# A change to a kernel

A Trainium2 kernel in raw Bass. Each change is traced through the code before it is run; then its result is given, and at the end why.

## The inputs

From the reference program:

~~~python
kernel_name = 'mk_conv_preact_d2_conv_nchw32_21909f'
_drawn_inputs = setup_inputs
def setup_inputs(seed: int = 0):
    np.random.seed(seed)
    _w = jnp.asarray
    def _rec_inputs():
        import jax
        import jax.numpy as jnp
        _gk = jax.random.key(seed)
        x = -0.000125 + 0.9999 * jax.random.normal(jax.random.fold_in(_gk, 1), (16, 32, 256, 256), jnp.float32)
        return x
    x = _rec_inputs()
    def _L0_conv_setup():
        import jax, jax.numpy as jnp
        import numpy as np
        MODES1 = 16
        MODES2 = 16
        key = jax.random.key(seed)
        k1, k2, k3 = jax.random.split(key, 3)
        B, Cin, Cout, H, W = (16, 32, 32, 256, 256)
        scale = (1.0 / (Cin * Cout)) ** 0.5
        x = jax.random.normal(k1, (B, Cin, H, W), dtype=jnp.float32)
        w_real = jax.random.normal(k2, (Cin, Cout, MODES1, MODES2), dtype=jnp.float32) * scale
        w_imag = jax.random.normal(k3, (Cin, Cout, MODES1, MODES2), dtype=jnp.float32) * scale
        return {'x': x, 'w_real': w_real, 'w_imag': w_imag}
    _L0_conv_all = _L0_conv_setup()
    _L0_conv_in = {k: v for k, v in _L0_conv_all.items() if k in ('w_real', 'w_imag', )}
    del _L0_conv_all
    def _L1_conv_setup():
        import jax, jax.numpy as jnp
        import numpy as np
        key = jax.random.key(seed)
        k1, k2, k3 = jax.random.split(key, 3)
        x = jax.random.normal(k1, (8, 32, 128, 128), dtype=jnp.float32)
        weight = jax.random.normal(k2, (32, 32, 3, 3), dtype=jnp.float32)
        bias = jax.random.normal(k3, (32,), dtype=jnp.float32)
        return {'x': x, 'weight': weight, 'bias': bias, 'stride': 1, 'padding': 1}
    _L1_conv_all = _L1_conv_setup()
    _L1_conv_in = {k: v for k, v in _L1_conv_all.items() if k in ('weight', 'bias', )}
    del _L1_conv_all
    return {
        "x": x,
        "L0_conv_w_real": _L0_conv_in["w_real"],
        "L0_conv_w_imag": _L0_conv_in["w_imag"],
        "L1_conv_weight": _L1_conv_in["weight"],
        "L1_conv_bias": _L1_conv_in["bias"],
    }
def setup_inputs(seed=0):
    import zlib
    import numpy as np
    out = dict(_drawn_inputs(seed))
    spreads = {}
    factors = {'L0_conv_w_real': 8.0, 'L0_conv_w_imag': 8.0, 'L1_conv_weight': 4.816}
    for name, (base, spread) in spreads.items():
        noise = np.random.default_rng([zlib.crc32(name.encode()), seed]).standard_normal(out[name].shape)
        drawn = base * np.exp(spread * noise) if base else spread * noise
        out[name] = jnp.asarray(drawn.astype(out[name].dtype))
    for name, factor in factors.items():
        out[name] = (out[name] * factor).astype(out[name].dtype)
    return out
~~~

## The kernel

This version passes the check below. Parts that the changes do not touch are left out, as marked.

~~~python
import concourse.bass as bass
from concourse import mybir
from contextlib import ExitStack
B, C, H, W = 16, 32, 256, 256
N = H * W
M = 16
P = 128
EPS = 1e-5
K3 = 3
FFT = 512
CUT = (FFT - H) // 2
OUTW = H + K3 - 1 - CUT
NBLK = 33
COL0 = W - 4 * NBLK
# ... lines 15 to 22 left out
def bass_spectral_then_conv(nc: bass.Bass, x, w_real, w_imag, conv_w, conv_b,
# ... lines 24 to 27 left out
    with ctx:
# ... lines 29 to 32 left out
        img = [sb(f"img{k}", [P, 2, C, W], f32) for k in range(2)]
# ... lines 34 to 50 left out
        half = sb("half", [P, 3, 512], f32)
        edge = sb("edge", [2, 2, 9 * P], f32)
        gn = sb("gn", [P, 2, NBLK, OUTW], f16)
        prod_sum = sb("prod_sum", [32, 2, C], f32)
        junk = sb("junk", [P, 3 * C], f32)
        edge_out = sb("edge_out", [NBLK, 2, P], f32)
# ... lines 57 to 63 left out
        ident = sb("ident", [P, P], f32)
# ... lines 65 to 71 left out
        sc = sb("sc", [P, 32], f32)
        bank = [ctx.enter_context(nc.psum_tensor(f"bank{k}", [P, 512], f32)) for k in range(8)]
        wflat = gn[:, :, :, :].rearrange("p a b c -> p (a b c)").bitcast(f32)[:, 0:2 * 2048]\
            .rearrange("p (r f) -> p r f", r=2)
        edge_rows = bank[2][:, 128:128 + 2 * NBLK]
        MAXES, NU0, RNU0, NU1, RNU1, ALPHA, BETA, NUV, NUV2, NUM, BIAS_CD = range(11)
        MU, MS, MUSQ, VAR, VE, RS, XS, DC, DOX, DOO, U0, SIG, A0, A1, A2, GS, GB, ROOT, ROOT2 = range(19)
        def col(t, k, n=1):
            return t[:, k:k + n]
# ... lines 81 to 129 left out
        packed = sem("packed")
        corner_mm = sem("corner_mm")
        edge_turned = sem("edge_turned")
        z_ready = sem("z_ready")
        g_hi = sem("g_hi")
        g_lo = sem("g_lo")
        edge_mm = sem("edge_mm")
        edge_sb = sem("edge_sb")
        edge_back = [sem(f"edge_back{k}") for k in range(2)]
        edge_added = sem("edge_added")
        edge_done = sem("edge_done")
# ... lines 141 to 148 left out
        PIECES = [(u, j) for u in range(9) for j in range(4 * u, min(4 * u + 5, NBLK))]
# ... lines 150 to 153 left out
        def pieces_in(slot):
            return PIECES[sum(SLOTS[:slot]):sum(SLOTS[:slot + 1])]
        def banks_ending_in(slot):
            return [u for u, j in pieces_in(slot) if j == min(4 * u + 4, NBLK - 1)]
        def conv_ps(u):
            return bank[4 + u % 2]
        EDGE_J = [(0, 8), (8, 16), (16, 24), (24, NBLK)]
        CORNER = [(4 * k, min(4 * k + 4, NBLK)) for k in range(9)]
        QS = (3, 2, 0, 1)
        xr = x.rearrange("b (q c) (t p) w -> b t q p c w", q=4, t=2)
        outr = out.rearrange("b (q c) (t p) w -> b t q p c w", q=4, t=2)
        LAST = samples - 1
        PAIRS = (samples - 2) // 2
        def over_samples(eng, step):
            step(0, 0, 0)
            if PAIRS:
                with eng.Fori(0, PAIRS) as p:
# ... lines 171 to 184 stand in the diff
            for ri, w in enumerate((w_real, w_imag)):
                sp.dma_start(wflat[:, ri, :], w.rearrange("i (a o) m n -> (i a) (o m n)", a=4))\
                    .then_inc(weights_in, 16)
            sp.dma_start(shared[0:C, 0:288].rearrange("c (o k) -> c o k", k=9),
                         conv_w.rearrange("o c a b -> c o (a b)")).then_inc(weights_in, 16)
            sp.dma_start(nu[0:C, BIAS_CD:BIAS_CD + 1], conv_b.rearrange("(c a) -> c a", a=1)).then_inc(weights_in, 16)
            for dst, src in ((cf, cf_d), (lt, l_d), (cst, cst_d), (et, e_d), (ident, ident_d), (rep, rep_d),
                             (mask2, m2_d), (mask_g, mg_d), (dw_is, dw_d), (sel, sel_d)):
                sp.dma_start(dst[:], src).then_inc(tables_in, 16)
            for s in range(4):
                for ri, w in enumerate((w_real, w_imag)):
                    sp.dma_start(img[1][32 * s:32 * s + 32, ri].rearrange("p c w -> p (c w)"),
                                 w.rearrange("i o m n -> i (o m n)")).then_inc(slot_in[s], 16)
            for q in QS:
                for t in range(2):
                    sp.dma_start(img[0][:, t, 8 * q:8 * q + 8, :], xr[0, t, q]).then_inc(loaded[0][q], 16)
            sp.wait_ge(weights_done, 1)
            for q in QS:
                for t in range(2):
                    sp.dma_start(img[1][:, t, 8 * q:8 * q + 8, :], xr[1, t, q]).then_inc(loaded[1][q], 16)
            def turn_over(n, k, load):
                def send(t, q, first=0):
                    sp.dma_start(outr[n - 1, t, q, first:P], img[1 - k][first:P, t, 8 * q:8 * q + 8, :])\
                        .then_inc(stored[t][q], 16)
                def fetch(t, q):
                    sp.dma_start(img[1 - k][:, t, 8 * q:8 * q + 8, :], xr[n + 1, t, q]).then_inc(loaded[1 - k][q], 16)
                sp.wait_ge(x1_low, 16 * n)
                for q in QS:
                    send(1, q, OUTW - CUT)
                sp.wait_ge(edge_done, n)
                sp.dma_start(out[n - 1, :, CUT:OUTW, :].rearrange("c h w -> h c w"), img[1 - k][0:OUTW - CUT, 1])\
# ... lines 216 to 235 left out
            turn_over(LAST, 1, False)
            turn_over(samples, 0, False)
            for t in range(2):
                for q in range(4):
                    sp.wait_ge(stored[t][q], 16 * samples)
            sp.wait_ge(edge_stored, 16 * samples)
        @block.tensor
        def _(pe):
            def setup():
                pe.wait_ge(tables_in, 160)
                pe.wait_ge(peak_col, 2)
                nc.tensor.matmul(bank[0][0:1, 0:P], col(sc, 0), ident[:, :], start=True, stop=True)
                nc.tensor.matmul(bank[0][0:1, P:2 * P], col(sc, 1), ident[:, :], start=True, stop=True).then_inc(peak_row, 1)
                pe.wait_ge(ones_set, 1)
                pe.wait_ge(peak_got, 1)
                nc.tensor.matmul(bank[1][:, 0:2], ones[0:1, :], sc[0:1, 2:4], start=True, stop=True).then_inc(peak_all, 1)
                nc.tensor.matmul(bank[2][:, 0:288], rep[:, :], shared[0:C, 0:288], start=True, stop=True)
# ... lines 253 to 259 stand in the diff
                    for k, (r, a, gh, wh) in enumerate(terms):
                        nc.tensor.matmul(bank[6][0:NBLK, i * P:i * P + 64], gn[:, gh, :, r],
                                         wconv[:, wh, a, 4 * C:6 * C], start=(k == 0), stop=False, skip_group_check=True)
                        last = nc.tensor.matmul(bank[6][0:NBLK - 1, i * P:i * P + P], gn[:, gh, 1:NBLK, r],
                                                wconv[:, wh, a, 0:4 * C], start=False, stop=(k == len(terms) - 1),
# ... lines 265 to 272 stand in the diff
                hi = TAPW if j < 4 * u + 4 else 4
                at = (j - 1 - 4 * u + (1 if lo else 0)) * P
                jobs = [(a, gh, wh) for gh, wh in ((0, 0), (0, 1), (1, 0)) for a in range(K3)]
                ends = j == min(4 * u + 4, NBLK - 1)
                for k, (a, gh, wh) in enumerate(jobs):
                    last = nc.tensor.matmul(conv_ps(u)[:, at:at + (hi - lo) * C], gn[:, gh, j, 2 - a:2 - a + P],
                                            wconv[:, wh, a, lo * C:hi * C], start=(j == 4 * u and k == 0),
# ... lines 280 to 297 stand in the diff
                                                start=True, stop=True)
                last.then_inc(edge_turned, 1)
            def conv_slot(n, slot):
                for u, j in pieces_in(slot):
                    if (u, j) == (5, 20):
                        pe.wait_ge(s2_read, n + 2)
                    conv_piece(n, u, j)
            def step(n, use, k):
                prev = n - 1
                has_prev = not isinstance(n, int) or n > 0
                if has_prev:
                    pe.wait_ge(t_lo, 16 * n)
                for i, q in enumerate(QS):
                    pe.wait_ge(loaded[k][q], 32 * (use + 1))
                    if i > 0 or has_prev:
                        pe.wait_ge(cols_sb, 4 * n + i)
                    for t in range(2):
                        for j in range(4):
                            last = nc.tensor.matmul(
# ... lines 317 to 323 stand in the diff
                        pe.wait_ge(turn_sb, 4 * n + i)
                    for e in range(2):
                        for h in range(2):
# ... lines 327 to 338 stand in the diff
                    for k4 in range(4):
                        ab, h = k4 // 2, k4 % 2
                        last = nc.tensor.matmul(bank[3][:, 32 * g:32 * g + 96],
                                                turned[:, h, 16 * ab + 4 * g:16 * ab + 4 * g + 4, :],
# ... lines 343 to 349 stand in the diff
                for m in range(M):
                    terms = [(ri, wh, xh) for wh, xh in ((0, 0), (0, 1), (1, 0)) for ri in range(2)]
                    for t, (ri, wh, xh) in enumerate(terms):
                        rhs = xdiag[:, 2 * m + xh].rearrange("p s (g e) -> p (s g) e", e=3)[:, :, ri:ri + 2]
                        last = nc.tensor.matmul(bank[3][:, 32 * m:32 * m + 32], wmix[:, wh, ri, m, :], rhs,
# ... lines 355 to 360 stand in the diff
                    for s in range(4):
                        last = nc.tensor.transpose(bank[ri][:, P * s:P * s + P],
                                                   obroad[:, 4 * ri + s].rearrange("p c f -> p (c f)"), ident[:, :])
                last.then_inc(oturn_mm, 1)
                for g in range(4):
                    last = nc.tensor.transpose(bank[7][0:32, P * g:P * g + P], xnorm[:, g], ident[:, :])
                last.then_inc(xturn_mm, 1)
                if has_prev:
                    conv_slot(prev, 2)
                pe.wait_ge(ostat_ready, n + 1)
                def over_w(r):
                    if r == 1:
                        pe.wait_ge(ospec_ready, n + 1)
                    for o in range(2):
                        for c in range(4):
                            last = nc.tensor.matmul(bank[r % 2][32 * c:32 * c + 32, o * W:o * W + W],
                                                    ostat[:, 2 * r + o, :], cst[:, :], start=True, stop=True)
                    last.then_inc(t_mm, 1)
                over_w(0)
                over_w(1)
                for r in range(16):
                    pe.wait_ge(t_lo, 16 * n + r + 1)
                    if r == 0 and has_prev:
# ... lines 384 to 387 left out
                        if r == 1 and t == 1:
                            pe.wait_ge(xt_read, n + 1)
                        nc.tensor.matmul(bank[2 + 4 * (r % 2) + t][:, :], et[:, t, :], trow[r % 2], start=True, stop=True)\
                            .then_inc(s_mm, 1)
                    if r < 14:
                        over_w(r + 2)
                    if r + 3 == S2_SLOT:
                        pe.wait_ge(prods_ready, n + 1)
                        if has_prev:
                            pe.wait_ge(conv_added, 9 * prev + 4)
                        nc.tensor.matmul(bank[5][:, 0:2 * C], ones[0:32, :], prod_sum[:, :, :], start=True, stop=True)
                        nc.tensor.matmul(bank[5][:, 2 * C:3 * C], sel[:, 0:P], ospec[:, 0:C], start=True, stop=True)\
                            .then_inc(s2_mm, 1)
                    if has_prev:
                        conv_slot(prev, 3 + r)
            setup()
# ... lines 404 to 413 stand in the diff
                conv_piece(LAST, u, j)
        @block.scalar
        def _(act):
            def edge_out_copy(n):
                act.wait_ge(edge_mm, n + 1)
                src = bank[6][:, 0:2 * P].rearrange("p (i f) -> p i f", i=2)
                nc.scalar.activation(edge_out[0:32, :, :], src[0:32], ACT.Copy, scale=nu[0:32, BETA:BETA + 1])
                nc.scalar.activation(edge_out[32:33, :, 0:64], src[32:33, :, 0:64], ACT.Copy,
                                     scale=nu[32:33, BETA:BETA + 1]).then_inc(edge_sb, 1)
                act.wait_ge(edge_sb, n + 1)
            def edge_out_send(n, first):
                for q in (first, first + 1):
                    j0, j1 = EDGE_J[q]
                    if q >= 2:
                        act.wait_ge(edge_added, 3 * n + q - 1)
                    for i in range(2):
                        act.dma_start(edge[i:i + 1, q % 2, 0:P * (j1 - j0)].rearrange("p (j f) -> p j f", f=P),
                                      edge_out[j0:j1, i, :]).then_inc(edge_back[q % 2], 16)
            act.wait_ge(nu_set, 1)
            for s in range(4):
                act.wait_ge(slot_in[s], 32)
                rows = slice(32 * s, 32 * s + 32)
                for ri in range(2):
# ... lines 437 to 466 stand in the diff
                    pack(n - 1, 1 - k, 0)
                    pack(n - 1, 1 - k, 1)
                for i, q in enumerate(QS):
                    act.wait_ge(cols_mm, 4 * n + i + 1)
                    if i >= 2:
                        act.wait_ge(turn_mm, 4 * n + i - 1)
                    elif has_prev:
# ... lines 474 to 481 stand in the diff
                    dst = turned[:, :, :, 8 * q:8 * q + 8].rearrange("p h m c -> p h c m")
# ... lines 483 to 497 stand in the diff
                for s in range(4):
# ... lines 499 to 507 stand in the diff
                    src = bank[3][rows, :].rearrange("p (n s g e) -> p g s n e", n=M, s=4, g=4)[:, g]
                    nc.scalar.activation(opair[rows, 1], src, ACT.Copy).then_inc(act_step, 1)
                act.wait_ge(act_step, 6 * n + 4)
                pairs = opair[:, :, :, :, :].rearrange("p r s n e -> p r (s n) e")
                nc.scalar.activation(pairs[:, 0, :, 0], pairs[:, 1, :, 1], ACT.Copy).then_inc(act_step, 1)
                nc.scalar.activation(pairs[:, 0, :, 1], pairs[:, 1, :, 0], ACT.Copy, scale=-1.0).then_inc(act_step, 1)
                act.wait_ge(act_step, 6 * n + 6)
# ... lines 515 to 521 stand in the diff
                    nc.scalar.activation(dst, bank[ri][:, :].rearrange("p (s g o) -> p s g o", s=4, g=4),
                                         ACT.Copy, scale=O_DOWN).then_inc(ostat_hi, 1)
                nc.scalar.activation(ospec, bank[1][0:32, :], ACT.Copy).then_inc(ospec_ready, 1)
                def rows_hi(r):
                    act.wait_ge(t_mm, 16 * n + r + 1)
                    nc.scalar.activation(trow[r % 2], bank[r % 2][:, :], ACT.Copy, scale=T_DOWN).then_inc(t_hi, 1)
                rows_hi(0)
                for r in range(16):
                    if r < 15:
                        rows_hi(r + 1)
                    act.wait_ge(s_mm, 32 * n + 2 * r + 2)
                    if r >= 2:
# ... lines 534 to 539 stand in the diff
                if has_prev:
                    act.wait_ge(edge_done, n)
# ... lines 542 to 551 stand in the diff
        @block.gpsimd
        def _(pool):
            nc.gpsimd.memset(xdiag[:, :, :, :], 0.0).then_inc(cleared, 1)
            nc.gpsimd.memset(edge_out[:, :, :], 0.0).then_inc(cleared, 1)
            nc.gpsimd.memset(bias_rows[:, :], 0.0).then_inc(cleared, 1)
            pool.wait_ge(cleared, 3)
# ... lines 558 to 576 stand in the diff
                    pool.wait_ge(s_copied, 16 * n + r + 1)
# ... lines 578 to 584 stand in the diff
        def _(dve):
            nc.vector.memset(ones[:, :], 1.0).then_inc(ones_set, 1)
            count = [0]
            def link(ins):
                count[0] += 1
                ins.then_inc(dve_setup, 1)
                dve.wait_ge(dve_setup, count[0])
            def setup():
                dve.wait_ge(weights_in, 64)
                nc.vector.tensor_reduce(col(sc, 4), wflat.rearrange("p r f -> p (r f)"), AX.X, ALU.max).then_inc(dve_setup, 1)
                nc.vector.tensor_reduce(col(sc, 5), wflat.rearrange("p r f -> p (r f)"), AX.X, ALU.min).then_inc(dve_setup, 1)
                nc.vector.memset(col(sc, 6, 4), 0.0).then_inc(dve_setup, 1)
                count[0] += 3
                dve.wait_ge(dve_setup, 3)
                link(nc.vector.tensor_reduce(sc[0:C, 6:7], shared[0:C, 0:288], AX.X, ALU.max))
                link(nc.vector.tensor_reduce(sc[0:C, 7:8], shared[0:C, 0:288], AX.X, ALU.min))
                link(nc.vector.tensor_reduce(sc[0:C, 8:9], nu[0:C, BIAS_CD:BIAS_CD + 1], AX.X, ALU.max))
# ... lines 602 to 627 left out
                for d in range(4):
                    for a in range(K3):
                        part = wide[:, a, d * C:(d + 3) * C]
                        link(nc.vector.scalar_tensor_tensor(part, taps[:, a].rearrange("p b o -> p (b o)"),
                                                            col(dw_is, d), part, ALU.mult, ALU.add))
                link(nc.vector.tensor_copy(wconv[:, 0], wide))
                nc.vector.tensor_tensor(wconv[:, 1], wide, wconv[:, 0], ALU.subtract).then_inc(wconv_set, 1)
                dve.wait_ge(bias_in, 64)
                link(nc.vector.tensor_scalar(bias_rows[:, :], bias_rows[:, :], col(nu, RNU0), 2.0 ** 9 / W_UP, ALU.mult, ALU.mult))
                link(nc.vector.tensor_copy(bias_half[:, :], bias_rows[:, :]))
                link(nc.vector.tensor_tensor(bias_half[64:P, :], bias_rows[64:P, :], bias_half[64:P, :], ALU.subtract))
                for s in range(4):
                    rows = slice(32 * s, 32 * s + 32)
                    for ri in range(2):
                        dve.wait_ge(mix_hi, 2 * s + ri + 1)
                        for g in range(4):
                            src = img[1][rows, ri].rearrange("p c w -> p (c w)")\
                                .rearrange("p (o g s n) -> p g s n o", o=C, g=4, s=4)[:, g, s]
                            hi, lo = (wmix[rows, h, ri].rearrange("p n (g o) -> p g n o", g=4)[:, g] for h in range(2))
                            last = nc.vector.scalar_tensor_tensor(lo, src, nu[rows, RNU0:RNU0 + 1], hi, ALU.mult, ALU.subtract)
                last.then_inc(weights_done, 1)
                dve.wait_ge(cleared, 3)
# ... lines 650 to 660 stand in the diff
                def conv_adds(slot):
                    if has_prev:
                        for u in banks_ending_in(slot):
                            conv_add(n - 1, 1 - k, u)
                def then(ins):
                    at[0] += 1
                    ins.then_inc(dve_step, 1)
                    dve.wait_ge(dve_step, STEPS * n + at[0])
                def rsqrt(to, v, asked, root):
                    dve.wait_ge(asked, n + 1)
                    dve.wait_ge(root, n + 1)
                    then(nc.vector.reciprocal(col(sc, to), col(sc, ROOT)))
                    then(nc.vector.tensor_tensor(col(sc, ROOT2), col(sc, to), col(sc, to), ALU.mult))
                    then(nc.vector.tensor_tensor(col(sc, ROOT2), col(sc, ROOT2), col(sc, v), ALU.mult))
                    then(nc.vector.tensor_scalar(col(sc, ROOT2), col(sc, ROOT2), -0.5, 1.5, ALU.mult, ALU.add))
                    then(nc.vector.tensor_tensor(col(sc, to), col(sc, to), col(sc, ROOT2), ALU.mult))
                for i, q in enumerate(QS):
                    dve.wait_ge(loaded[k][q], 32 * (use + 1))
                    for c in range(8 * q, 8 * q + 8):
                        last = nc.vector.bn_stats(stats[:, c, :], img[k][:, :, c, :])
                then(last)
                mean, var = stats[:, :, 1:5:3], stats[:, :, 2:6:3]
                then(nc.vector.tensor_tensor(meansq[:, :, :], mean, mean, ALU.mult))
                if has_prev:
                    dve.wait_ge(sums_mm, n)
                nc.vector.tensor_copy(moments[:, 0], mean)
                nc.vector.scalar_tensor_tensor(moments[:, 1], var, 1.0 / 256, meansq[:, :, :], ALU.mult, ALU.add)\
# ... lines 688 to 690 left out
                for kind, to in ((0, MU), (1, MS)):
                    then(nc.vector.tensor_tensor_reduce(
                        out=meansq[:, :, :].rearrange("p c e -> p (c e)"), in0=bank[2][:, 64 * kind:64 * kind + 64],
                        in1=mask2[:, :, :].rearrange("p c e -> p (c e)"), scale=1.0, scalar=0.0,
                        op0=ALU.mult, op1=ALU.add, accum_out=col(sc, to)))
                then(nc.vector.tensor_tensor(col(sc, MUSQ), col(sc, MU), col(sc, MU), ALU.mult))
                then(nc.vector.tensor_tensor(col(sc, VAR), col(sc, MS), col(sc, MUSQ), ALU.subtract))
                nc.vector.tensor_scalar(col(sc, VE), col(sc, VAR), 0.0, EPS, ALU.max, ALU.add).then_inc(var_ready, 1)
# ... lines 699 to 702 left out
                if has_prev:
                    dve.wait_ge(xturn_mm, n)
                    dve.wait_ge(xdiag_ready, 4 * n)
                nc.vector.tensor_scalar(xnorm[:, :, :, :].rearrange("p g n e -> p (g n e)"), bank[3][:, 0:P],
                                        col(sc, XS), None, ALU.mult).then_inc(spec_read, 1)
                dve.wait_ge(spec_read, n + 1)
                then(nc.vector.tensor_tensor(xnorm[0:32, 0, 0, 1:2], xnorm[0:32, 0, 0, 1:2], sc[0:32, DC:DC + 1], ALU.add))
                xn = xnorm[:, :, :, :].rearrange("p g n e -> p n g e")
                then(nc.vector.tensor_copy(xtri[:, :, 0, :, 0:2], xn))
                then(nc.vector.tensor_tensor(xtri[:, :, 1, :, 0:2], xn, xtri[:, :, 0, :, 0:2], ALU.subtract))
                tri = xtri[:, :, :, :, :].rearrange("p n h g e -> p (n h g) e")
                nc.vector.tensor_scalar(tri[:, :, 2], tri[:, :, 0], -1.0, None, ALU.mult).then_inc(xtri_ready, 1)
                conv_adds(0)
                conv_adds(1)
                for ri in range(2):
                    dve.wait_ge(ostat_hi, 2 * n + ri + 1)
                    for s in range(4):
                        lo = ostat[64:P, :, :].rearrange("p o (g r s) -> p r s g o", g=4, r=2)[:, ri, s]
                        src = bank[ri][64:P, P * s:P * s + P].rearrange("p (g o) -> p g o", g=4)
# ... lines 722 to 727 stand in the diff
                for s in range(4):
                    last = nc.vector.tensor_tensor(prod_ox[:, P * s:P * s + P].rearrange("p (g c) -> p g c", g=4), xt[:, s],
                                                   ospec[:, P * s:P * s + P].rearrange("p (g c) -> p g c", g=4), ALU.mult)
                last.then_inc(xt_read, 1)
                def s2():
                    def step_done(ins):
                        at[0] += 1
                        ins.then_inc(dve_step, 1)
                    def previous_step():
                        dve.wait_ge(dve_step, STEPS * n + at[0])
                    step_done(nc.vector.tensor_tensor(prod_oo, ospec, ospec, ALU.mult))
                    yield
                    previous_step()
                    step_done(nc.vector.tensor_scalar(prod_oo[:, 0:C], prod_oo[:, 0:C], sel[:, P:P + 1], None, ALU.mult))
                    dve.wait_ge(xt_read, n + 1)
                    nc.vector.tensor_reduce(prod_sum[:, 0, :], prod_ox.rearrange("p (k c) -> p c k", c=C), AX.X, ALU.add)
                    yield
                    previous_step()
                    nc.vector.tensor_reduce(prod_sum[:, 1, :], prod_oo.rearrange("p (k c) -> p c k", c=C), AX.X, ALU.add)\
# ... lines 747 to 750 left out
                    for i, to in enumerate((DOX, DOO, U0)):
                        step_done(nc.vector.tensor_tensor_reduce(
                            out=junk[:, i * C:i * C + C], in0=bank[5][:, C * i:C * i + C], in1=mask_g[:, :],
                            scale=1.0, scalar=0.0, op0=ALU.mult, op1=ALU.add, accum_out=col(sc, to)))
# ... lines 755 to 759 left out
                    nc.vector.scalar_tensor_tensor(col(sc, A2), col(sc, U0), col(nu, NUM), col(sc, MU), ALU.mult, ALU.add)
# ... lines 761 to 763 left out
                    nc.vector.scalar_tensor_tensor(col(sc, A0), col(sc, A0), col(nu, NUV), col(sc, VAR), ALU.mult, ALU.add)
                    nc.vector.tensor_tensor(col(sc, A2), col(sc, A2), col(nu, BIAS_CD), ALU.add)
# ... lines 766 to 768 left out
                    step_done(nc.vector.scalar_tensor_tensor(col(sc, A0), col(sc, A1), col(nu, NUV2), col(sc, A0),
                                                             ALU.mult, ALU.add))
                    yield
                    previous_step()
                    nc.vector.tensor_scalar(col(sc, A0), col(sc, A0), 0.0, EPS, ALU.max, ALU.add).then_inc(var1_ready, 1)
# ... lines 774 to 787 left out
                    step_done(nc.vector.tensor_scalar(t, t, -0.5, 1.5, ALU.mult, ALU.add))
# ... lines 789 to 793 left out
                    step_done(nc.vector.tensor_scalar(col(sc, GS), y, G_UP, None, ALU.mult))
                    yield
                    previous_step()
                    nc.vector.scalar_tensor_tensor(col(sc, GB), col(sc, A2), -1.0, col(sc, GS), ALU.mult, ALU.mult)\
                        .then_inc(znorm_scalars, 1)
                def add_x(r):
                    dve.wait_ge(s_mm, 32 * n + 2 * r + 1)
                    part = img[k][:, 0, 2 * r:2 * r + 2, :].rearrange("p c w -> p (c w)")
                    nc.vector.scalar_tensor_tensor(part, bank[2 + 4 * (r % 2)][:, :], col(nu, ALPHA), part, ALU.mult, ALU.add)\
                        .then_inc(x1_up, 1)
                def rows_lo(r):
                    dve.wait_ge(t_hi, 16 * n + r + 1)
                    lo = trow[r % 2][64:P, :]
                    nc.vector.scalar_tensor_tensor(lo, bank[r % 2][64:P, :], T_DOWN, lo, ALU.mult, ALU.subtract).then_inc(t_lo, 1)
                rows_lo(0)
                rest = s2()
                for r in range(16):
                    next(rest, None)
                    if r < 15:
                        rows_lo(r + 1)
                    next(rest, None)
                    add_x(r)
                    conv_adds(2 + r)
                assert next(rest, "over") == "over"
                conv_adds(18)
                assert at[0] == STEPS, at[0]
# ... lines 820 to 825 stand in the diff
DVE_STEPS = 30
def _tables():
    import numpy as np
    p = np.arange(P)
    m = np.arange(M)
    def halves(a):
        hi = a.astype(np.float16)
        return hi, (a - hi).astype(np.float16)
    h = np.arange(2)[None, :, None] * P + p[:, None, None]
    ang = 2 * np.pi * (h * m % H) / H
    cf = np.concatenate([np.cos(ang), np.sin(ang)], -1).astype(np.float32)
    ang = 2 * np.pi * (h * m % W) / W
    lt = np.zeros((P, 4, 96), np.float32)
    for half in range(2):
        c, s = np.cos(ang[:, half]), np.sin(ang[:, half])
        lt[:, half, 0:32:2], lt[:, half, 1:32:2] = -s, c
        lt[:, 2 + half, 0:32:2], lt[:, 2 + half, 1:32:2] = -c, -s
# ... lines 843 to 862 left out
    return {"cf": cf, "lt": lt, "cst": cst, "et": et, "ident": np.eye(P, dtype=np.float32),
# ... lines 864 to 881 left out
~~~

## The check

Each version is built for the chip and then run in the instruction-level simulator with its race detector on. The run must end, and the outputs must be finite and agree with the reference within bounds. A version can fail by a data race, a semaphore race, a deadlock, NaN or inf, wrong values, a read of memory that it has not written, or a refusal by the build. The simulator fills memory that was never written with NaN and refuses most reads of bytes that still belong to an earlier tile.

## Change 1, to the kernel above

~~~diff
--- before.py
+++ after.py
@@ -171,14 +171,21 @@
                     step(2 * p + 1, p, 1)
                     step(2 * p + 2, p + 1, 0)
             step(LAST, LAST // 2, 1)
-        def corner(v, part):
-            if v < 9:
-                j0, j1 = CORNER[v]
+        def edge_chunk(k, q):
+            w0, w1 = 4 * EDGE_J[q][0], min(4 * EDGE_J[q][1], OUTW)
+            return img[k][0:2, 1, :, w0:w1], edge[0:2, q % 2, 0:C * (w1 - w0)].rearrange("p (w o) -> p o w", o=C)
+        EDGE = 6
+        TURNS = 10
+        def group(s):
+            return s if s < EDGE else s - 1
+        def corner(s, part):
+            if s != EDGE:
+                j0, j1 = CORNER[group(s)]
                 w = P * (j1 - j0)
-                return half[:, v % 3, 0:w], w, gn[:, part, j0:j1, 2:OUTW]
-            return half[:, v % 3, 0:2 * NBLK], 2 * NBLK, gn[:, part, :, 0:2]
-        def corner_in(z, v):
-            return z.rearrange("p (j h) -> p j h", h=P) if v < 9 else z.rearrange("p (j r) -> p j r", r=2)
+                return half[:, s % 3, 0:w], w, gn[:, part, j0:j1, 2:OUTW]
+            return half[:, s % 3, 0:2 * NBLK], 2 * NBLK, gn[:, part, :, 0:2]
+        def corner_in(z, s):
+            return z.rearrange("p (j h) -> p j h", h=P) if s != EDGE else z.rearrange("p (j r) -> p j r", r=2)
         block = ctx.enter_context(nc.Block())
         @block.sync
         def _(sp):
@@ -253,7 +260,7 @@
                 nc.tensor.matmul(bank[3][:, 0:1], rep[:, :], nu[0:C, BIAS_CD:BIAS_CD + 1], start=True, stop=True)\
                     .then_inc(conv_rep, 1)
             def conv_edge(n):
-                pe.wait_ge(g_lo, 10 * n + 10)
+                pe.wait_ge(g_lo, TURNS * n + TURNS)
                 for i in range(2):
                     pairs = [(OUTW - 1, 1), (OUTW - 2, 2)] if i == 0 else [(OUTW - 1, 2)]
                     terms = [(r, a, gh, wh) for r, a in pairs for gh, wh in ((0, 0), (0, 1), (1, 0))]
@@ -265,8 +272,8 @@
                                                 skip_group_check=True)
                 last.then_inc(edge_mm, 1)
             def conv_piece(n, u, j):
-                if u == 0 and j == 0:
-                    pe.wait_ge(g_lo, 10 * n + 10)
+                if j == 0 or j >= 16 and j % 4 == 0:
+                    pe.wait_ge(g_lo, TURNS * n + EDGE + 1 + max(0, j // 4 - EDGE + 1))
                 if j == 4 * u and u >= 2:
                     pe.wait_ge(conv_added, 9 * n + u - 1)
                 lo = 0 if j > 4 * u else 4
@@ -280,18 +287,19 @@
                                             stop=(ends and k == len(jobs) - 1), skip_group_check=True)
                 if ends:
                     last.then_inc(conv_mm, 1)
-            def corner_turn(n, v):
+            def corner_turn(n, s):
+                v = group(s)
                 if v == 0:
                     pe.wait_ge(x1_up, 16 * n + 16)
                     pe.wait_ge(s_copied, 16 * n + 16)
                 if v >= 2:
-                    pe.wait_ge(z_ready, 10 * n + v - 1)
+                    pe.wait_ge(z_ready, TURNS * n + (s - 1 if s < EDGE or v == 8 else s - 2))
                 pe.wait_ge(packed, 9 * n + v + 1)
                 for j in range(CORNER[v][1] - CORNER[v][0]):
-                    last = nc.tensor.transpose(bank[6 + v % 2][:, P * j:P * j + P], half[:, v % 3, P * j:P * j + P], ident[:, :])
+                    last = nc.tensor.transpose(bank[6 + v % 2][:, P * j:P * j + P], half[:, s % 3, P * j:P * j + P], ident[:, :])
                 last.then_inc(corner_mm, 1)
             def edge_turn(n, k, i):
-                for j in range(NBLK * i // 4, NBLK * (i + 1) // 4):
+                for j in range(NBLK * i // 3, NBLK * (i + 1) // 3):
                     for d in range(4):
                         last = nc.tensor.matmul(edge_rows[32 * d:32 * d + 32, 2 * j:2 * j + 2],
                                                 img[k][96:P, 0, :, COL0 + 4 * j + d], ident[96:P, P - 2:P],
@@ -317,7 +325,7 @@
                                 bank[0][32 * j:32 * j + 32, :], cf[:, t, :],
                                 img[k][:, t, 8 * q + j:8 * q + j + 5:4, :], start=(t == 0), stop=(t == 1))
                     last.then_inc(cols_mm, 1)
-                    if has_prev:
+                    if has_prev and 2 * i != EDGE:
                         corner_turn(prev, 2 * i)
                     pe.wait_ge(cols_sb, 4 * n + i + 1)
                     if i > 0 or has_prev:
@@ -327,12 +335,15 @@
                             last = nc.tensor.transpose(bank[1][:, (h * 2 + e) * P:(h * 2 + e + 1) * P],
                                                        colsum[:, i % 2, e * W + h * P:e * W + h * P + P], ident[:, :])
                     last.then_inc(turn_mm, 1)
-                    if has_prev:
+                    if has_prev and i < 3:
                         edge_turn(prev, 1 - k, i)
                         corner_turn(prev, 2 * i + 1)
+                if has_prev:
+                    pe.wait_ge(z_ready, TURNS * prev + EDGE + 1)
                 pe.wait_ge(moments_ready, n + 1)
                 nc.tensor.matmul(bank[2][:, 0:P], ones[:, :], moments[:, :, :, :], start=True, stop=True).then_inc(sums_mm, 1)
                 if has_prev:
+                    corner_turn(prev, 7)
                     corner_turn(prev, 8)
                 pe.wait_ge(turn_sb, 4 * n + 4)
                 for g in range(4):
@@ -343,7 +354,7 @@
                                                 lt[:, k4, :], start=(k4 == 0), stop=(k4 == 3))
                 last.then_inc(spec_mm, 1)
                 if has_prev:
-                    conv_edge(prev)
+                    corner_turn(prev, 9)
                     conv_slot(prev, 0)
                 pe.wait_ge(xdiag_ready, 4 * n + 4)
                 pe.wait_ge(spec_read, n + 1)
@@ -355,6 +366,7 @@
                                                 start=(t == 0), stop=(t == len(terms) - 1))
                 last.then_inc(mix_mm, 1)
                 if has_prev:
+                    conv_edge(prev)
                     conv_slot(prev, 1)
                 pe.wait_ge(obroad_ready, n + 1)
                 for ri in range(2):
@@ -404,10 +416,11 @@
             over_samples(pe, step)
             pe.wait_ge(x1_up, 16 * samples)
             pe.wait_ge(s_copied, 16 * samples)
-            for v in range(9):
-                corner_turn(LAST, v)
-                if v < 4:
-                    edge_turn(LAST, 1, v)
+            for t in range(TURNS):
+                if t != EDGE:
+                    corner_turn(LAST, t)
+                if t < 3:
+                    edge_turn(LAST, 1, t)
             conv_edge(LAST)
             pe.wait_ge(conv_added, 9 * LAST)
             for u, j in PIECES:
@@ -437,30 +450,31 @@
                     src = img[1][rows, ri].rearrange("p c w -> p (c w)").rearrange("p (o g s n) -> p s n g o", o=C, g=4, s=4)[:, s]
                     dst = wmix[rows, 0, ri].rearrange("p n (g o) -> p n g o", g=4)
                     nc.scalar.activation(dst, src, ACT.Copy, scale=nu[rows, RNU0:RNU0 + 1]).then_inc(mix_hi, 1)
-            def pack(n, k, v):
-                if v == 0:
+            def pack(n, k, s):
+                if s == EDGE or s >= TURNS:
+                    return
+                if s == 0:
                     act.wait_ge(x1_low, 16 * n + 16)
-                if v >= 3:
-                    act.wait_ge(g_lo, 10 * n + v - 2)
-                j0, j1 = CORNER[v]
+                if s >= 3:
+                    act.wait_ge(g_lo, TURNS * n + s - 2)
+                j0, j1 = CORNER[group(s)]
                 src = img[k][:, 1, :, COL0 + 4 * j0:COL0 + 4 * j1].rearrange("p c w -> p w c")
-                nc.scalar.activation(half[:, v % 3, 0:P * (j1 - j0)].rearrange("p (w c) -> p w c", c=C), src, ACT.Copy)\
+                nc.scalar.activation(half[:, s % 3, 0:P * (j1 - j0)].rearrange("p (w c) -> p w c", c=C), src, ACT.Copy)\
                     .then_inc(packed, 1)
-            def normalise(n, v):
-                if v < 9:
-                    act.wait_ge(corner_mm, 9 * n + v + 1)
+            def normalise(n, k, s):
+                if s == EDGE:
+                    act.wait_ge(edge_turned, 3 * n + 3)
+                    act.wait_ge(g_lo, TURNS * n + s - 2)
                 else:
-                    act.wait_ge(edge_turned, 4 * n + 4)
-                if v == 0:
+                    act.wait_ge(corner_mm, 9 * n + group(s) + 1)
+                if s == 0:
                     act.wait_ge(znorm_scalars, n + 1)
-                if v == 9:
-                    act.wait_ge(g_lo, 10 * n + v - 2)
-                z, w, dst = corner(v, 0)
-                src = bank[6 + v % 2][:, 0:w] if v < 9 else edge_rows
-                nc.scalar.activation(z, src, ACT.Identity, bias=col(sc, GB), scale=col(sc, GS))\
-                    .then_inc(z_ready, 1)
-                act.wait_ge(z_ready, 10 * n + v + 1)
-                nc.scalar.activation(dst, corner_in(z, v), ACT.Copy).then_inc(g_hi, 1)
+                z, w, dst = corner(s, 0)
+                src = bank[6 + group(s) % 2][:, 0:w] if s != EDGE else edge_rows
+                nc.scalar.activation(z, src, ACT.Identity, bias=col(sc, GB), scale=col(sc, GS)).then_inc(z_ready, 1)
+                act.wait_ge(z_ready, TURNS * n + s + 1)
+                nc.scalar.activation(dst, corner_in(z, s), ACT.Copy).then_inc(g_hi, 1)
+                pack(n, k, s + 2)
             def step(n, use, k):
                 has_prev = not isinstance(n, int) or n > 0
                 if has_prev:
@@ -474,8 +488,7 @@
                         act.wait_ge(turn_mm, 4 * n)
                     nc.scalar.activation(colsum[:, i % 2, :], bank[0][:, :], ACT.Copy).then_inc(cols_sb, 1)
                     if has_prev:
-                        normalise(n - 1, 2 * i)
-                        pack(n - 1, 1 - k, 2 * i + 2)
+                        normalise(n - 1, 1 - k, 2 * i)
                     act.wait_ge(turn_mm, 4 * n + i + 1)
                     if i == 0 and not has_prev:
                         act.wait_ge(wconv_set, 1)
@@ -483,15 +496,13 @@
                     nc.scalar.activation(dst, bank[1][:, :].rearrange("p (h c m) -> p h c m", h=2, c=8),
                                          ACT.Copy).then_inc(turn_sb, 1)
                     if has_prev:
-                        normalise(n - 1, 2 * i + 1)
-                        if i < 3:
-                            pack(n - 1, 1 - k, 2 * i + 3)
-                if has_prev:
-                    normalise(n - 1, 8)
+                        normalise(n - 1, 1 - k, 2 * i + 1)
+                if has_prev:
+                    normalise(n - 1, 1 - k, 8)
                 act.wait_ge(var_ready, n + 1)
                 nc.scalar.activation(col(sc, ROOT), col(sc, VE), ACT.Sqrt).then_inc(dev_ready, 1)
                 if has_prev:
-                    normalise(n - 1, 9)
+                    normalise(n - 1, 1 - k, 9)
                 act.wait_ge(xtri_ready, n + 1)
                 if has_prev:
                     act.wait_ge(mix_mm, n)
@@ -499,9 +510,6 @@
                     rows = slice(32 * s, 32 * s + 32)
                     nc.scalar.activation(xdiag[rows, :, s, :], xtri[rows].rearrange("p n h g e -> p (n h) (g e)"),
                                          ACT.Copy).then_inc(xdiag_ready, 1)
-                if has_prev:
-                    edge_out_copy(n - 1)
-                    edge_out_send(n - 1, 0)
                 act.wait_ge(mix_mm, n + 1)
                 for g in range(4):
                     rows = slice(32 * g, 32 * g + 32)
@@ -515,7 +523,8 @@
                 src = opair[:, :, :, :, :].rearrange("p r s n e -> p (r s) (n e)").unsqueeze(2).broadcast_to([P, 8, 4, 32])
                 nc.scalar.activation(obroad, src, ACT.Copy).then_inc(obroad_ready, 1)
                 if has_prev:
-                    edge_out_send(n - 1, 2)
+                    edge_out_copy(n - 1)
+                    edge_out_send(n - 1, 0)
                 act.wait_ge(oturn_mm, n + 1)
                 for ri in range(2):
                     dst = ostat[:, :, :].rearrange("p o (g r s) -> p r s g o", g=4, r=2)[:, ri]
@@ -534,6 +543,8 @@
                         act.wait_ge(x1_low, 16 * n + r - 1)
                     nc.scalar.activation(half[:, r % 2, :], bank[3 + 4 * (r % 2)][:, :], ACT.Copy,
                                          scale=col(nu, ALPHA)).then_inc(s_copied, 1)
+                    if r == 0 and has_prev:
+                        edge_out_send(n - 1, 2)
                     if r == ROOT_STEP:
                         act.wait_ge(var1_ready, n + 1)
                         nc.scalar.activation(col(sc, ROOT), col(sc, A0), ACT.Sqrt).then_inc(dev1_ready, 1)
@@ -542,10 +553,8 @@
             over_samples(act, step)
             pack(LAST, 1, 0)
             pack(LAST, 1, 1)
-            for v in range(10):
-                normalise(LAST, v)
-                if v < 7:
-                    pack(LAST, 1, v + 2)
+            for t in range(TURNS):
+                normalise(LAST, 1, t)
             edge_out_copy(LAST)
             edge_out_send(LAST, 0)
             edge_out_send(LAST, 2)
@@ -558,19 +567,17 @@
             for c in range(4):
                 pool.dma_start(bias_rows[32 * c:32 * c + 1, :], conv_b.rearrange("(a c) -> a c", a=1)).then_inc(bias_in, 16)
             def edge_add(n, k):
-                for q, (j0, j1) in enumerate(EDGE_J):
-                    w0, w1 = 4 * j0, min(4 * j1, OUTW)
-                    pool.wait_ge(edge_back[q % 2], 64 * n + 32 * (q // 2) + 32)
-                    rows = img[k][0:2, 1, :, w0:w1]
-                    src = edge[0:2, q % 2, 0:C * (w1 - w0)].rearrange("p (w o) -> p o w", o=C)
+                for q in (2, 3):
+                    pool.wait_ge(edge_back[q % 2], 64 * n + 64)
+                    rows, src = edge_chunk(k, q)
                     nc.gpsimd.tensor_tensor(rows, rows, src, ALU.add).then_inc(edge_added if q < 3 else edge_done, 1)
             def low_half(n, v):
-                pool.wait_ge(g_hi, 10 * n + v + 1)
+                pool.wait_ge(g_hi, TURNS * n + v + 1)
                 z, w, hi = corner(v, 0)
                 nc.gpsimd.tensor_tensor(corner(v, 1)[2], corner_in(z, v), hi, ALU.subtract).then_inc(g_lo, 1)
             def step(n, use, k):
                 if not isinstance(n, int) or n > 0:
-                    for v in range(10):
+                    for v in range(TURNS):
                         low_half(n - 1, v)
                     edge_add(n - 1, 1 - k)
                 for r in range(16):
@@ -578,7 +585,7 @@
                     part = img[k][:, 1, 2 * r:2 * r + 2, :].rearrange("p c w -> p (c w)")
                     nc.gpsimd.tensor_tensor(part, part, half[:, r % 2, :], ALU.add).then_inc(x1_low, 1)
             over_samples(pool, step)
-            for v in range(10):
+            for v in range(TURNS):
                 low_half(LAST, v)
             edge_add(LAST, 1)
         @block.vector
@@ -650,11 +657,17 @@
             def conv_add(n, k, u):
                 dve.wait_ge(conv_mm, 9 * n + u + 1)
                 if u == 0:
-                    dve.wait_ge(edge_turned, 4 * n + 4)
+                    dve.wait_ge(edge_turned, 3 * n + 3)
                 w = min(16, OUTW - 16 * u)
                 x1 = img[k][:, 0, :, 16 * u:16 * u + w]
                 ps = conv_ps(u)[:, 0:w * C].rearrange("p (w o) -> p o w", o=C)
                 nc.vector.scalar_tensor_tensor(x1, ps, col(nu, BETA), x1, ALU.mult, ALU.add).then_inc(conv_added, 1)
+            def edge_add(n, k):
+                dve.wait_ge(packed, 9 * n + 9)
+                for q in (0, 1):
+                    dve.wait_ge(edge_back[q % 2], 64 * n + 32)
+                    rows, src = edge_chunk(k, q)
+                    nc.vector.tensor_tensor(rows, rows, src, ALU.add).then_inc(edge_added, 1)
             def step(n, use, k):
                 has_prev = not isinstance(n, int) or n > 0
                 at = [0]
@@ -722,6 +735,8 @@
                         last = nc.vector.scalar_tensor_tensor(lo, src, O_DOWN, lo, ALU.mult, ALU.subtract)
                 then(last)
                 nc.vector.tensor_copy(ostat[:, :, 4], bias_half[:, :]).then_inc(ostat_ready, 1)
+                if has_prev:
+                    edge_add(n - 1, 1 - k)
                 dve.wait_ge(xturn_mm, n + 1)
                 dve.wait_ge(ospec_ready, n + 1)
                 xt = bank[7][0:32, :].rearrange("p (g s c) -> p s g c", g=4, s=4)
@@ -820,6 +835,7 @@
             STEPS = DVE_STEPS
             setup()
             over_samples(dve, step)
+            edge_add(LAST, 1)
             for u in range(9):
                 conv_add(LAST, 1, u)
 O_SCALE_INV = 2.0 ** -15
~~~

### Trace

1. Hunks in order.
- Helpers: `edge_chunk`, `EDGE = 6`, `TURNS = 10`, `group`; `half` indexed by slot `s % 3`, `gn` by group.
- PE `conv_piece`: new `g_lo` targets; `conv_edge` keeps its target, now written with `TURNS`. `corner_turn`: slot `s`, group `v`, bank 6/7, `z_ready`, `packed`. `edge_turn`: three parts instead of four (bank 2, `edge_turned`).
- PE step: group skipped at slot 6, `z_ready` wait before the sums matmul in bank 2, turns 7 and 8 after it, 9 after `spec_mm`; `conv_edge` (bank 6) moved after `mix_mm`. PE tail follows.
- ACT: `pack` and `normalise` by slot, `pack` called inside `normalise`; `edge_out_copy` and first sends after `obroad_ready`, second sends after r=0's `s_copied`; tail.
- Pool: `edge_add` keeps q=2,3. DVE: new `edge_add` for q=0,1, in the step and the tail, incrementing `edge_added`; `conv_add` waits `3 * n + 3`.

2. Slots and groups. `group` gives 0..5 for s=0..5, then 7→6, 8→7, 9→8. Bank reuse: s=7 (v=6, bank 6) needs group 4, slot 4, `z_ready` 10n+5 = s-2. s=8 needs slot 5, count 6 = s-2. s=9 (v=8) needs group 6, slot 7, count 8 = s-1. The expression yields exactly these. For s<6, s-1 is slot s-2's count.

3. `half` reuse. `pack` at s≥3 waits `TURNS * n + s - 2`, the `g_lo` of slot s-3, which held the same third. Slot 6 has no pack, but `normalise` waits `g_lo` 10n+4 (slot 3) before writing third 0. Pack 9 waits for 10n+7, slot 6's low half. `packed` counts nine, because slot 6 and s≥10 return early; the PE's `9 * n + v + 1` agrees.

4. Does the ACT/PE interleave lock? In i=3, ACT runs `normalise` 6 after `edge_turned` 3n+3, met by PE in i=0..2, and packs 8 once slot 5's low half is done. It waits `turn_mm` 4n+4, which PE reaches without needing turn 7. `normalise` 7 needs PE's turn 7, behind `z_ready` 10·prev+7 (slot 6, done) and `moments_ready`, which DVE raises from loads and earlier sums. Turn 8 needs pack 8, done in `normalise` 6. Turn 9 needs slot 7 normalised and pack 9, both inside `normalise` 7. `normalise` 8 then `var_ready` then 9 follow. No cycle.

5. Bank 2. `edge_turn` covers j 0..10, 11..21, 22..32, so all 33. It begins after turn 0's `x1_up` and `s_copied` waits, which retire earlier readers. ACT reads `edge_rows` in `normalise` 6 and PE waits `z_ready` 7 before the sums matmul, so ACT and PE do not share the bank at once. The bank rule in the Trainium skill's page "PSUM — Partial Sum Buffer" is kept.

6. `conv_piece`. j=0 waits 10n+7: slots 0..6, thus groups 0..5 (j 0..23) and edge columns. j=24 waits 8, j=28 waits 9, j=32 waits 10, matching slots 7, 8, 9. Pieces (5,24), (6,28), (7,32) are caught by `j % 4 == 0`. All `gn` reads are covered.

7. Bank 6 after the move. `conv_edge` waits `g_lo` 10n+10, so group 8 has been read. The next writer of bank 6 is the r=1 matmul. `edge_out_copy` ends with a wait on `edge_sb`, and ACT issues `ostat_hi` after it; DVE's `ostat_ready` and then PE follow. Ordered.

8. New DVE `edge_add`. Operands are partitions 0:2, fp32, SBUF, legal, same quadrant. The `img` bytes were finished by `x1_low`, which ACT awaited in `pack` 0, and DVE waits `packed` 9n+9. `edge_back[q]` at 64n+32 comes from two DMAs of 16; no third can be in flight on that semaphore before q's `edge_added`, if `edge_added` means what it did.

9. Does it? Before, only Pool raised `edge_added`, in order q=0,1,2. Now DVE raises it for q=0,1 and Pool for q=2 (`edge_added if q < 3 else edge_done`). ACT waits `3 * n + q - 1`: 3n+1 before sending q=2, 3n+2 before q=3. The second should mean that DVE finished q=1. Could Pool's q=2 increment supply it?

10. Inside the steps: `edge_out_send(n - 1, 2)` sits at r=0 after ACT's `act.wait_ge(s_mm, 32 * n + 2 * r + 2)`. PE issues those matmuls after `t_lo` 16n+1, raised by `rows_lo(0)`, which follows `edge_add` in DVE's program. The Trainium skill's page "PSUM — Partial Sum Buffer" states the VectorE queue is strict FIFO. Both DVE increments therefore precede the q=2 send, and Pool's increment follows it. Steps close.

11. The tail differs. ACT runs `edge_out_copy(LAST)`, `edge_out_send(LAST, 0)`, `edge_out_send(LAST, 2)` back to back, with no `s_mm` wait. Take base B = 3·LAST:
- ACT issues sends 0 and 1.
- DVE waits `edge_back[0]`, adds q=0: `edge_added` = B+1.
- ACT passes B+1 and sends q=2 on `edge_back[0]`.
- DVE's q=1 still waits `edge_back[1]` ≥ 64n+32.
- Pool waits only `edge_back[0]` ≥ 64n+64, adds q=2, increments.

Does anything place DVE's q=1 before Pool's q=2? Pool's wait leads to ACT's q=2 DMA, and that to B+1, which is DVE's q=0 only. Send 1 was issued before send 2, but the Trainium skill's DMA page says that completion is not FIFO per issuing engine. No edge exists.

12. So ACT's wait for B+2 can be met by DVE q=0 plus DVE q=1, or by DVE q=0 plus Pool q=2. In the second case the q=3 DMA overwrites `edge[.., 1, ..]` before DVE has read q=1, and its increments mix with q=1's on `edge_back[1]`. `edge_done`, and the store behind it, then no longer imply the q=1 add. The memory conflict is a consequence of the ambiguous wait.

13. Remaining places. `edge_out` reuse next sample is held by ACT's `edge_done` wait. Pool blocks on q=2's `edge_back` until ACT's r=0, and ACT's first `x1_low` demand comes at r=2, so no lock. `conv_add` waits the new total of three.

14. Weighing. Slots, bank reuse, `gn` coverage and waits all close. One fault remains, at the last sample: a shared `edge_added` raised by two unordered engines under a partial-count wait. Typical timing would favour DVE first and give right values, so it shows only to a detector that reasons by ordering. The forecast is a semaphore race at ACT's wait for `3 * LAST + 2`.

Verdict before the run: it fails with a semaphore race (chance of passing: 22 in 100).

### Result

The version failed with a semaphore race.

~~~text
SemaphoreRace: Pool (I-5984) increments semaphore 169:edge_added from 47 to 48 and is not ordered after Activation (I-5618)'s wait for it >= 47, which can be met by DVE (I-7338) (incremented it to 47) and also by this update: on hardware the wait may pass after either.
~~~

## Trying a fix

Steps 11 and 12 found it: 47 is 3·15+2, ACT's wait before q=3; Pool's q=2 supplies 48 unordered with DVE's q=1. Pool must start after both DVE adds; ACT's wait before q=2 covers both engines, since that DMA releases Pool.

~~~diff
--- before.py
+++ after.py
@@ -439,5 +439,5 @@
                     j0, j1 = EDGE_J[q]
                     if q >= 2:
-                        act.wait_ge(edge_added, 3 * n + q - 1)
+                        act.wait_ge(edge_added, 3 * n + 2)
                     for i in range(2):
                         act.dma_start(edge[i:i + 1, q % 2, 0:P * (j1 - j0)].rearrange("p (j f) -> p j f", f=P),
~~~

Both waits now ask for 3n+2, and Pool's q=2 add needs the DMA sent after the first, so its increment follows both DVE increments. Neither DVE add depends on sends q=2 or q=3, hence no new cycle; inside the steps both increments already precede the send. Totals stay at three per sample. The remaining risk is a second fault hidden behind this message, for example in the moved `conv_edge` or the DVE adds. Chance of passing: 90 in 100.

The patched version passed the check.

The run confirms that ordering Pool's q=2 add after both DVE adds removes the race; the patched version was not run on a chip. It cures the fault. In the tail it gives up one overlap: the q=2 transfer, which reuses the bytes of q=0, now also waits for q=1's add. "Pool must start after both DVE adds" is so only while both engines share one counter and ACT's wait before q=3 asks for less than its total.

## Why change 1 failed

The rule: an increment that a wait did not count, and that is large enough to meet the wait in place of a counted one, is safe only if it is ordered after the wait, or after the increments that the wait counted. The message reports that Pool's increment is not ordered after ACT's wait, and that the wait may pass after either update; step 11 shows that nothing orders it after DVE's q=1 increment either. Before the change Pool raised every count in program order, which protected these lines. On a chip the harm is possible (not run): the q=3 DMA could overwrite `edge` chunk 1 before DVE reads it.

The trace in hindsight. The forecast was right. Steps 11 and 12 decided it, and they hold: the tail lacks the `s_mm` path of step 10. The result settles the doubt that step 8 left open, whether `edge_added` still "means what it did". The reported count lies in the last sample, as step 14 said, which fits step 10's closing of the earlier samples. The early q=3 transfer of step 12 was not what the run reported; in the patched version it is ordered after DVE's q=1 add.

To carry over. When part of a sequence that raises one counter moves to another engine, check each partial-count wait for increments from both engines that nothing orders. Check the tail after the loop separately, since a wait that ordered them inside the loop may be missing there.
